# A change to a kernel

A Trainium2 kernel in raw Bass. Each change is traced through the code before it is run; then its result is given, and at the end why.

## The inputs

The reference program's inputs, by name, type and shape:

~~~text
L0_attn_a_x: float32 [2, 512, 256]
L0_attn_a_block_values: float32 [128, 64, 64, 16]
L0_attn_a_cols: int32 [128]
L0_attn_a_rows: int32 [128]
L0_attn_b_Wq: float32 [2048, 256]
L0_attn_b_Wk: float32 [512, 256]
L0_attn_b_Wv: float32 [512, 256]
L0_attn_b_Wo: float32 [256, 2048]
L0_attn_b_q_scale: float32 [128]
L0_attn_b_k_scale: float32 [128]
L0_ffn_gate_w: float32 [16, 256]
L0_ffn_w13: float32 [16, 352, 256]
L0_ffn_w2: float32 [16, 256, 176]
L0_ffn_sw13: float32 [704, 256]
L0_ffn_sw2: float32 [256, 352]
~~~

## The kernel

This version passes the check below. Parts that the changes do not touch are left out, as marked.

~~~python
from contextlib import ExitStack
import concourse.bass as bass
from concourse import mybir
F32 = mybir.dt.float32
F32R = mybir.dt.float32r
BF16 = mybir.dt.bfloat16
I32 = mybir.dt.int32
ALU = mybir.AluOpType
ACT = mybir.ActivationFunctionType
AX_X = mybir.AxisListType.X
P = 128
B, C, D = 2, 512, 256
NT = B * C // P
GC = C // P
KH = D // P
NBLK, BS, KS = 128, 64, 16
NCB = C // BS
NST = KS // 2
HO = BS // 2
XPITCH = 272
NE, EI, TOPK = 16, 176, 6
NRT = NE * EI // P
SI = 2 * EI
SHARED = (SI - 2 * P, P, P)
NSH = len(SHARED)
NTILE = NSH + NRT
HALF = B * C // 2
NH, NKV, HD = 16, 4, 128
REP = NH // NKV
NU = B * REP
NQ = C // P
POFF = [P * (j * (j + 1) // 2) for j in range(NQ + 1)]
TOFF = [P * sum(NQ - i for i in range(k)) for k in range(NQ + 1)]
LN_EPS = 1e-5
QK_EPS = 1e-6
MASKED = -1e30
def layernorm_engines(tag, ctx, nc, cm, pm, ps):
    sb = lambda n, s, d: ctx.enter_context(nc.sbuf_tensor(f"{tag}_{n}", s, d))
# ... lines 39 to 44 left out
    X = pm["X"]
# ... lines 46 to 63 left out
    def pool(g):
        g.wait_ge(s["var_ready"], 1)
        g.tensor_tensor(rstd[:], var_eps[:], pm["minus_half"][:, 0:NT], ALU.pow).then_inc(s["rstd_ready"], 1)
# ... lines 67 to 73 left out
    def scalar(a):
        for b in range(KH * 2):
            kh, half = b % KH, b // KH
            a.wait_ge(s["xt_ready"], b + 1)
            a.activation(xt_hi[:, kh, half * HALF:half * HALF + HALF], ps[b][:], ACT.Copy).then_inc(s["xt_hi_done"], 1)
    return xt_hi, xt_lo, s["xt_lo_done"], dict(vector=vector, pool=pool, tensor=tensor, scalar=scalar)
def conv_phase(nc, cm, pm, ps, ins, wconv):
    with ExitStack() as ctx:
        sb = lambda n, s, d: ctx.enter_context(nc.sbuf_tensor(f"cv_{n}", s, d))
# ... lines 83 to 93 left out
        ones = sb("ones", [P, 1], F32)
# ... lines 95 to 104 left out
        X = pm["X"]
        block = ctx.enter_context(nc.Block())
        BANKS = 4
        OB = HO // BANKS
        @block.sync
        def _(sp):
            sp.dma_start(colrow[:, 0:1], ins["cols"].rearrange("(n a) -> n a", a=1)).then_inc(s["cr_in"], 16)
            sp.dma_start(colrow[:, 1:2], ins["rows"].rearrange("(n a) -> n a", a=1)).then_inc(s["cr_in"], 16)
            for h in range(4):
                sp.dma_start(raw[h][:], wconv[h]).then_inc(raw_in[h], 16)
            with sp.Fori(1, NST // 2) as i:
                for h in range(4):
                    sp.wait_ge(s["summed"], i * 4 * BANKS + (h - 4 + 1) * BANKS)
                    sp.dma_start(raw[h][:], wconv[bass.ds(i * 4 + h, 1)].rearrange("a n f -> (a n) f"))\
                      .then_inc(raw_in[h], 16)
# ... lines 120 to 149 left out
        def _(g):
            g.iota(pair_iota[:], pattern=[[1, NCB * NCB]], base=0, channel_multiplier=0).then_inc(s["iota_done"], 1)
            g.memset(ones[:], 1.0).then_inc(s["const_done"], 1)
            g.memset(zeros[:], 0.0).then_inc(s["const_done"], 1)
            g.memset(pm["minus_half"][:], -0.5).then_inc(s["const_done"], 1)
            g.memset(pm["ident"][:], 0.0).then_inc(s["const_done"], 1)
            g.memset(pm["ident_b"][:], 0.0).then_inc(s["const_done"], 1)
            g.memset(pm["causal"][:], 0.0).then_inc(s["const_done"], 1)
            g.memset(xc_hi[:].bitcast(F32), 0.0).then_inc(s["pads_ready"], 1)
            g.memset(xc_lo[:].bitcast(F32), 0.0).then_inc(s["pads_ready"], 1)
            g.wait_ge(s["const_done"], 6)
            for m in (pm["ident"], pm["ident_b"]):
                g.affine_select(out=m[:], in_=m[:], compare_op=ALU.not_equal, fill=1.0, base=0,
                                pattern=[[-1, P]], channel_multiplier=1)
            g.affine_select(out=pm["causal"][:], in_=pm["causal"][:], compare_op=ALU.is_ge, fill=MASKED, base=0,
                            pattern=[[-1, P]], channel_multiplier=1)
            g.wait_ge(s["var_ready"], 1)
            g.tensor_tensor(rstd[:], var_eps[:], pm["minus_half"][:, 0:B * NCB], ALU.pow).then_inc(s["rstd_ready"], 1)
# ... lines 168 to 275 left out
def ffn_phase(nc, cm, pm, ps, ins, tag, out):
    with ExitStack() as ctx:
        sb = lambda n, s, d: ctx.enter_context(nc.sbuf_tensor(f"{tag}_{n}", s, d))
        xt_hi, xt_lo, xt_done, ln = layernorm_engines(tag, ctx, nc, cm, pm, ps)
        WC = KH * 2 * P
# ... lines 281 to 292 left out
        NEP = NE + 2
# ... lines 294 to 301 left out
        w_in = [cm(f"{tag}_w_in{i}") for i in range(2)]
        X = pm["X"]
        pg, pu, py = ps[0:2], ps[2:4], ps[4:8]
        block = ctx.enter_context(nc.Block())
        @block.sync
        def _(sp):
            sp.dma_start(gw[:], ins["gate_w"]).then_inc(s["gw_in"], 16)
            def load(m, slot, w13, w2, rows):
                sp.dma_start(wraw[slot][:, 0:KH * 2 * rows], w13).then_inc(w_in[slot], 16)
                sp.dma_start(wraw[slot][0:rows, WC:WC + D], w2).then_inc(w_in[slot], 16)
            r0 = 0
            for m, rows in enumerate(SHARED):
                if m >= 2:
                    sp.wait_ge(s["w2_lo_done"], m - 1)
                load(m, m % 2, ins[f"sw13_{m}"], ins["sw2"][r0:r0 + rows, :], rows)
                r0 += rows
            with sp.Fori(0, NRT // 2) as i:
                for u in range(2):
                    sp.wait_ge(s["w2_lo_done"], i * 2 + (NSH + u - 1))
                    load(None, (NSH + u) % 2, ins["w13"][bass.ds(i * 2 + u, 1)].rearrange("a p f -> (a p) f"),
                         ins["w2"][bass.ds(i * 2 + u, 1)].rearrange("a p f -> (a p) f"), P)
            if out is not None:
                for q in range(4):
                    sp.wait_ge(s["x_added"], q + 1)
                    b, g0 = divmod(2 * q, GC)
                    sp.dma_start(out[b].rearrange("(g p) t -> p g t", p=P)[:, g0:g0 + 2, :],
                                 X[:, 2 * q:2 * q + 2, :]).then_inc(s["out_done"], 16)
                sp.wait_ge(s["out_done"], 64)
        def weight_views(slot, rows):
            v13 = [x[slot][:, 0:KH * 2 * rows].rearrange("p (k g f) -> p k g f", k=KH, g=2) for x in (w_hi, w_lo)]
            v2 = [x[slot][0:rows, WC:WC + D] for x in (w_hi, w_lo)]
            return v13, v2
# ... lines 334 to 393 left out
            def scale(n, half):
                g.wait_ge(s["act_done"], n + 1)
                g.tensor_tensor(scaled[half][:], act[half][:], gate_rows[:, half * HALF:(half + 1) * HALF],
                                ALU.mult).then_inc(s["scaled_done"], 1)
# ... lines 398 to 423 left out
            def spread(x, n=NE):
                return x[:].unsqueeze(2).to_broadcast([P, NT, n])
# ... lines 426 to 498 left out
                v.tensor_tensor(dst, dst, py[q][:], ALU.add).then_inc(s["x_added"], 1)
# ... lines 500 to 561 left out
def attention_phase(nc, cm, pm, ps, ins):
    with ExitStack() as ctx:
        sb = lambda n, s, d: ctx.enter_context(nc.sbuf_tensor(f"at_{n}", s, d))
        xt_hi, xt_lo, xt_done, ln = layernorm_engines("at", ctx, nc, cm, pm, ps)
        GW = (REP + 2) * HD
        wraw = sb("wraw", [P, KH * GW], F32)
        wq_hi, wq_lo = sb("wq_hi", [P, KH, GW], F32R), sb("wq_lo", [P, KH, GW], F32R)
        oraw = sb("oraw", [P, REP * D], F32)
        wo_hi, wo_lo = sb("wo_hi", [P, REP, D], F32R), sb("wo_lo", [P, REP, D], F32R)
        scales, kq_scale = sb("scales", [P, 2], F32), sb("kq_scale", [P, 1], F32)
        ones = sb("ones", [P, 1], F32)
        ksum, ksum_eps, krs = sb("ksum", [P, NT], F32), sb("ksum_eps", [P, NT], F32), sb("krs", [P, NT], F32)
        ksq = sb("ksq", [P, NT, HD], F32)
        kn = sb("kn", [P, NT, HD], F32)
# ... lines 576 to 578 left out
        qsq = sb("qsq", [P, 2, C], F32)
        qsum, qrs = sb("qsum", [P, 2, NQ], F32), sb("qrs", [P, 2, NQ], F32)
        smax, sbias = sb("smax", [P, 2, NQ], F32), sb("sbias", [P, 2, NQ], F32)
        rsum, rrec = sb("rsum", [P, 2, NQ], F32), sb("rrec", [P, 2, NQ], F32)
        prob = sb("prob", [P, 2, POFF[NQ]], F32)
        pt_hi, pt_lo = sb("pt_hi", [P, 2, TOFF[NQ]], F32R), sb("pt_lo", [P, 2, TOFF[NQ]], F32R)
        ot_hi, ot_lo = sb("ot_hi", [P, NU, C], F32R), sb("ot_lo", [P, NU, C], F32R)
        s = {n: cm(f"at_{n}") for n in (
            "scale_in", "scale_ready", "ones_ready", "w_in", "o_in", "group_free", "wq_hi_done", "wq_lo_done",
            "wo_hi_done", "wo_lo_done", "kv_ready", "ksum_done", "ksum_eps_done", "krs_done", "kn_done", "kt_ready",
            "kt_hi_done", "kt_lo_done", "v_hi_done", "v_lo_done", "q_ready", "qsq_done", "qt_hi_done", "qt_lo_done",
            "qsum_ready", "qsum_done", "qrs_done", "s_ready", "max_done", "bias_done", "exp_done", "rec_done",
            "prob_done", "pt_ready", "pt_hi_done", "pt_lo_done", "o_ready", "ot_hi_done", "ot_lo_done", "y_ready",
            "x_added")}
        X = pm["X"]
        S_BANK = ((0, 0), (0, P), (1, 0), (2, 0))
        QSUM_COL = 3 * P
        Q_BANK, T_BANK, O_BANK, Y_BANK = 3, 4, 7, 4
        T_CUTS = (0, TOFF[1], TOFF[2], TOFF[4])
        block = ctx.enter_context(nc.Block())
        def steps_of(k):
            return (k if k < NU else None, k - 1 if 1 <= k <= NU else None, k - 2 if 2 <= k <= NU + 1 else None,
                    k + 1 if k + 1 < NU else None)
        @block.sync
        def _(sp):
            sp.dma_start(scales[:, 0:1], ins["q_scale"].rearrange("(d a) -> d a", a=1)).then_inc(s["scale_in"], 16)
            sp.dma_start(scales[:, 1:2], ins["k_scale"].rearrange("(d a) -> d a", a=1)).then_inc(s["scale_in"], 16)
            sp.dma_start(wraw[:], ins["wqkv"][0]).then_inc(s["w_in"], 16)
            sp.dma_start(oraw[:], ins["wo"][0]).then_inc(s["o_in"], 16)
            with sp.Fori(1, NKV) as g:
                sp.wait_ge(s["wq_lo_done"], g)
                sp.dma_start(wraw[:], ins["wqkv"][bass.ds(g, 1)].rearrange("a p f -> (a p) f")).then_inc(s["w_in"], 16)
                sp.wait_ge(s["wo_lo_done"], g)
                sp.dma_start(oraw[:], ins["wo"][bass.ds(g, 1)].rearrange("a p f -> (a p) f")).then_inc(s["o_in"], 16)
        @block.scalar
        def _(a):
            ln["scalar"](a)
            with a.Fori(0, NKV) as g:
                a.wait_ge(s["w_in"], g * 16 + 16)
                a.wait_ge(s["group_free"], g + 1)
                a.activation(wq_hi[:].rearrange("p k f -> p (k f)"), wraw[:], ACT.Copy).then_inc(s["wq_hi_done"], 1)
                a.wait_ge(s["o_in"], g * 16 + 16)
                a.activation(wo_hi[:].rearrange("p h d -> p (h d)"), oraw[:], ACT.Copy).then_inc(s["wo_hi_done"], 1)
                for q in range(4):
                    a.wait_ge(s["kv_ready"], g * 4 + (q + 1))
                    kv = ps[4 + q][:].rearrange("p (t f) -> p t f", t=2)
                    for j in range(2):
                        tt = 2 * q + j
                        a.activation(ksq[:, tt, :], kv[:, j, 0:HD], ACT.Square, accum_out=ksum[:, tt:tt + 1])\
                         .then_inc(s["ksum_done"], 1)
                    a.activation(v_hi[:, 2 * q:2 * q + 2, :], kv[:, :, HD:2 * HD], ACT.Copy).then_inc(s["v_hi_done"], 1)
                def query(u):
                    a.wait_ge(s["q_ready"], g * NU + (u + 1))
                    a.activation(qsq[:, u % 2, :], ps[Q_BANK][:], ACT.Square).then_inc(s["qsq_done"], 1)
                    a.activation(qt_hi[:, u % 2, :], ps[Q_BANK][:], ACT.Copy).then_inc(s["qt_hi_done"], 1)
                query(0)
                a.wait_ge(s["scale_ready"], 1)
                for b in range(B):
                    a.wait_ge(s["kt_ready"], g * B + (b + 1))
                    a.activation(kt_hi[:, b, :], ps[b][:], ACT.Copy, scale=kq_scale[:, 0:1]).then_inc(s["kt_hi_done"], 1)
                for k in range(NU + 2):
                    score, turn, value, ahead = steps_of(k)
                    if score is not None:
                        a.wait_ge(s["bias_done"], g * NU + (score + 1))
                        if score >= 2:
                            a.wait_ge(s["pt_ready"], g * 3 * NU + 3 * (score - 1))
                        for j in range(NQ):
                            bank, col = S_BANK[j]
                            n = P * (j + 1)
                            sl = score % 2
                            a.activation(prob[:, sl, POFF[j]:POFF[j + 1]], ps[bank][:, col:col + n], ACT.Exp,
                                         bias=sbias[:, sl, j:j + 1], scale=qrs[:, sl, j:j + 1],
                                         accum_out=rsum[:, sl, j:j + 1]).then_inc(s["exp_done"], 1)
                    if ahead is not None:
                        query(ahead)
                    if value is not None:
                        a.wait_ge(s["o_ready"], g * NU + (value + 1))
                        a.activation(ot_hi[:, value, :], ps[O_BANK][:], ACT.Copy).then_inc(s["ot_hi_done"], 1)
                    if turn is not None:
                        for c in range(3):
                            a.wait_ge(s["pt_ready"], g * 3 * NU + (3 * turn + c + 1))
                            n = T_CUTS[c + 1] - T_CUTS[c]
                            a.activation(pt_hi[:, turn % 2, T_CUTS[c]:T_CUTS[c + 1]], ps[T_BANK + c][:, 0:n], ACT.Copy)\
                             .then_inc(s["pt_hi_done"], 1)
        @block.gpsimd
        def _(p):
            p.memset(ones[:], 1.0).then_inc(s["ones_ready"], 1)
            ln["pool"](p)
            with p.Fori(0, NKV) as g:
                p.wait_ge(s["ksum_eps_done"], g + 1)
                p.tensor_tensor(krs[:], ksum_eps[:], pm["minus_half"][:, 0:NT], ALU.pow).then_inc(s["krs_done"], 1)
                for u in range(NU):
                    p.wait_ge(s["qsum_done"], g * NU + (u + 1))
                    p.tensor_tensor(qrs[:, u % 2, :], qsum[:, u % 2, :], pm["minus_half"][:, 0:NQ], ALU.pow)\
                     .then_inc(s["qrs_done"], 1)
                    if u == 0:
                        p.wait_ge(s["wo_hi_done"], g + 1)
                        p.tensor_tensor(wo_lo[:].rearrange("p h d -> p (h d)"), oraw[:],
                                        wo_hi[:].rearrange("p h d -> p (h d)").bitcast(F32), ALU.subtract)\
                         .then_inc(s["wo_lo_done"], 1)
        @block.vector
        def _(v):
            v.wait_ge(s["scale_in"], 32)
            v.tensor_tensor(kq_scale[:], scales[:, 0:1], scales[:, 1:2], ALU.mult).then_inc(s["scale_ready"], 1)
            ln["vector"](v)
            v.sem_inc(s["group_free"], 1)
            with v.Fori(0, NKV) as g:
                v.wait_ge(s["wq_hi_done"], g + 1)
                v.tensor_tensor(wq_lo[:].rearrange("p k f -> p (k f)"), wraw[:],
                                wq_hi[:].rearrange("p k f -> p (k f)").bitcast(F32), ALU.subtract)\
                 .then_inc(s["wq_lo_done"], 1)
                v.wait_ge(s["ksum_done"], g * NT + NT)
                v.tensor_scalar(ksum_eps[:], ksum[:], 1.0 / HD, QK_EPS, ALU.mult, ALU.add).then_inc(s["ksum_eps_done"], 1)
                for q in range(4):
                    v.wait_ge(s["v_hi_done"], g * 4 + (q + 1))
                    kv = ps[4 + q][:].rearrange("p (t f) -> p t f", t=2)
                    v.tensor_tensor(v_lo[:, 2 * q:2 * q + 2, :], kv[:, :, HD:2 * HD],
                                    v_hi[:, 2 * q:2 * q + 2, :].bitcast(F32), ALU.subtract).then_inc(s["v_lo_done"], 1)
                v.wait_ge(s["krs_done"], g + 1)
                for tt in range(NT):
                    kv = ps[4 + tt // 2][:].rearrange("p (t f) -> p t f", t=2)
                    v.tensor_scalar(kn[:, tt, :], kv[:, tt % 2, 0:HD], krs[:, tt:tt + 1], None, ALU.mult)\
                     .then_inc(s["kn_done"], 1)
                def query_low(u):
                    v.wait_ge(s["qt_hi_done"], g * NU + (u + 1))
                    v.tensor_tensor(qt_lo[:, u % 2, :], ps[Q_BANK][:], qt_hi[:, u % 2, :].bitcast(F32), ALU.subtract)\
                     .then_inc(s["qt_lo_done"], 1)
                def query_sum(u):
                    v.wait_ge(s["qsum_ready"], g * NU + (u + 1))
                    v.tensor_scalar(qsum[:, u % 2, :], ps[1][:, QSUM_COL:QSUM_COL + NQ], HD * QK_EPS, None, ALU.add)\
                     .then_inc(s["qsum_done"], 1)
                query_low(0)
                for b in range(B):
                    v.wait_ge(s["kt_hi_done"], g * B + (b + 1))
                    v.scalar_tensor_tensor(out=kt_lo[:, b, :], in0=ps[b][:], scalar=kq_scale[:, 0:1],
                                           in1=kt_hi[:, b, :].bitcast(F32), op0=ALU.mult, op1=ALU.subtract)\
                     .then_inc(s["kt_lo_done"], 1)
                query_sum(0)
                for k in range(NU + 2):
                    score, turn, value, ahead = steps_of(k)
                    if score is not None:
                        sl = score % 2
                        v.wait_ge(s["s_ready"], g * NU + (score + 1))
                        for j in range(NQ):
                            bank, col = S_BANK[j]
                            v.tensor_reduce(smax[:, sl, j:j + 1], ps[bank][:, col:col + P * (j + 1)], AX_X, ALU.max)\
                             .then_inc(s["max_done"], 1)
                        v.wait_ge(s["max_done"], g * NU * NQ + NQ * (score + 1))
                        v.wait_ge(s["qrs_done"], g * NU + (score + 1))
                        v.scalar_tensor_tensor(out=sbias[:, sl, :], in0=smax[:, sl, :], scalar=-1.0,
                                               in1=qrs[:, sl, :], op0=ALU.mult, op1=ALU.mult)\
                         .then_inc(s["bias_done"], 1)
                    if ahead is not None:
                        query_low(ahead)
                    if value is not None:
                        v.wait_ge(s["ot_hi_done"], g * NU + (value + 1))
                        v.tensor_tensor(ot_lo[:, value, :], ps[O_BANK][:], ot_hi[:, value, :].bitcast(F32),
                                        ALU.subtract).then_inc(s["ot_lo_done"], 1)
                    if ahead is not None:
                        query_sum(ahead)
                    if score is not None:
                        sl = score % 2
                        v.wait_ge(s["exp_done"], g * NU * NQ + NQ * (score + 1))
                        v.reciprocal(rrec[:, sl, :], rsum[:, sl, :]).then_inc(s["rec_done"], 1)
                        v.wait_ge(s["rec_done"], g * NU + (score + 1))
                        for j in range(NQ):
                            pj = prob[:, sl, POFF[j]:POFF[j + 1]]
                            v.tensor_scalar(pj, pj, rrec[:, sl, j:j + 1], None, ALU.mult).then_inc(s["prob_done"], 1)
                    if turn is not None:
                        for c in range(3):
                            v.wait_ge(s["pt_hi_done"], g * 3 * NU + (3 * turn + c + 1))
                            n = T_CUTS[c + 1] - T_CUTS[c]
                            dst = slice(T_CUTS[c], T_CUTS[c + 1])
                            v.tensor_tensor(pt_lo[:, turn % 2, dst], ps[T_BANK + c][:, 0:n],
                                            pt_hi[:, turn % 2, dst].bitcast(F32), ALU.subtract)\
                             .then_inc(s["pt_lo_done"], 1)
                for q in range(4):
                    v.wait_ge(s["y_ready"], g * 4 + (q + 1))
                    dst = X[:, 2 * q:2 * q + 2, :].rearrange("p t d -> p (t d)")
                    v.tensor_tensor(dst, dst, ps[Y_BANK + q][:], ALU.add).then_inc(s["x_added"], 1)
                v.wait_ge(s["x_added"], g * 4 + 4)
                v.sem_inc(s["group_free"], 1)
        @block.tensor
        def _(t):
            ln["tensor"](t)
            t.wait_ge(xt_done, 4)
            t.wait_ge(s["ones_ready"], 1)
            def triple(dst, lhs, rhs, start, stop):
                (lh, ll), (rh, rl) = lhs, rhs
                for q, (l, r) in enumerate(((lh, rh), (ll, rh), (lh, rl))):
                    m = t.matmul(dst, l, r, start=start and q == 0, stop=stop and q == 2)
                return m
            with t.Fori(0, NKV) as g:
                t.wait_ge(s["wq_lo_done"], g + 1)
                t.wait_ge(s["group_free"], g + 1)
                for q in range(4):
                    for j in range(2):
                        tok = slice((2 * q + j) * P, (2 * q + j + 1) * P)
                        for k in range(KH):
                            m = triple(ps[4 + q][:, j * 2 * HD:(j + 1) * 2 * HD],
                                       (xt_hi[:, k, tok], xt_lo[:, k, tok]),
                                       (wq_hi[:, k, REP * HD:GW], wq_lo[:, k, REP * HD:GW]), k == 0, k == KH - 1)
                    m.then_inc(s["kv_ready"], 1)
                def query(u):
                    b, h = divmod(u, REP)
                    if u >= 1:
                        t.wait_ge(s["qt_lo_done"], g * NU + u)
                    tok = slice(b * C, (b + 1) * C)
                    col = slice(h * HD, (h + 1) * HD)
                    for k in range(KH):
                        m = triple(ps[Q_BANK][:], (wq_hi[:, k, col], wq_lo[:, k, col]),
                                   (xt_hi[:, k, tok], xt_lo[:, k, tok]), k == 0, k == KH - 1)
                    m.then_inc(s["q_ready"], 1)
                def query_sum(u):
                    t.wait_ge(s["qsq_done"], g * NU + (u + 1))
                    if u >= 1:
                        t.wait_ge(s["exp_done"], g * NU * NQ + NQ * u)
                    for j in range(NQ):
                        m = t.matmul(ps[1][:, QSUM_COL + j:QSUM_COL + j + 1], qsq[:, u % 2, j * P:(j + 1) * P],
                                     ones[:, 0:1], start=True, stop=True)
                    m.then_inc(s["qsum_ready"], 1)
                def scores(u):
                    b, sl = u // REP, u % 2
                    t.wait_ge(s["qt_lo_done"], g * NU + (u + 1))
                    if u >= 1:
                        t.wait_ge(s["exp_done"], g * NU * NQ + NQ * u)
                    t.wait_ge(s["qsum_done"], g * NU + (u + 1))
                    for j in range(NQ):
                        bank, col = S_BANK[j]
                        q = slice(j * P, (j + 1) * P)
                        n = P * (j + 1)
                        triple(ps[bank][:, col:col + n], (qt_hi[:, sl, q], qt_lo[:, sl, q]),
                               (kt_hi[:, b, 0:n], kt_lo[:, b, 0:n]), True, False)
                        m = t.matmul(ps[bank][:, col + n - P:col + n], pm["ident_b"][:], pm["causal"][:],
                                     start=False, stop=True)
                    m.then_inc(s["s_ready"], 1)
                def transposes(u):
                    sl = u % 2
                    t.wait_ge(s["prob_done"], g * NU * NQ + NQ * (u + 1))
                    if u >= 1:
                        t.wait_ge(s["pt_lo_done"], g * 3 * NU + 3 * u)
                    for i in range(NQ):
                        bank = T_BANK + min(i, 2)
                        base = TOFF[i] - T_CUTS[min(i, 2)]
                        for j in range(i, NQ):
                            c = base + (j - i) * P
                            p0 = POFF[j] + i * P
                            m = t.transpose(ps[bank][:, c:c + P], prob[:, sl, p0:p0 + P], pm["ident"][:])
                        if i != 2:
                            m.then_inc(s["pt_ready"], 1)
                def values(u):
                    b, sl = u // REP, u % 2
                    t.wait_ge(s["pt_lo_done"], g * 3 * NU + 3 * (u + 1))
                    t.wait_ge(s["v_lo_done"], g * 4 + 4)
                    if u >= 1:
                        t.wait_ge(s["ot_lo_done"], g * NU + u)
                    for i in range(NQ):
                        src = slice(TOFF[i], TOFF[i + 1])
                        m = triple(ps[O_BANK][:, i * P:C], (v_hi[:, b * NQ + i, :], v_lo[:, b * NQ + i, :]),
                                   (pt_hi[:, sl, src], pt_lo[:, sl, src]), i == 0, i == NQ - 1)
                    m.then_inc(s["o_ready"], 1)
                query(0)
                t.wait_ge(s["kn_done"], g * NT + NT)
                for b in range(B):
                    for j in range(NQ):
                        m = t.transpose(ps[b][:, j * P:(j + 1) * P], kn[:, b * NQ + j, :], pm["ident"][:])
                    m.then_inc(s["kt_ready"], 1)
                t.wait_ge(s["qsq_done"], g * NU + 1)
                t.wait_ge(s["kt_lo_done"], g * B + B)
                for j in range(NQ):
                    m = t.matmul(ps[1][:, QSUM_COL + j:QSUM_COL + j + 1], qsq[:, 0, j * P:(j + 1) * P],
                                 ones[:, 0:1], start=True, stop=True)
                m.then_inc(s["qsum_ready"], 1)
                for k in range(NU + 2):
                    score, turn, value, ahead = steps_of(k)
                    if score is not None:
                        scores(score)
                    if value is not None:
                        values(value)
                    if ahead is not None:
                        query(ahead)
                    if turn is not None:
                        transposes(turn)
                    if ahead is not None:
                        query_sum(ahead)
                t.wait_ge(s["ot_lo_done"], g * NU + NU)
                t.wait_ge(s["wo_lo_done"], g + 1)
                for q in range(4):
                    for j in range(2):
                        tt = 2 * q + j
                        b, g0 = divmod(tt, NQ)
                        tok = slice(g0 * P, (g0 + 1) * P)
                        for h in range(REP):
                            m = triple(ps[Y_BANK + q][:, j * D:(j + 1) * D],
                                       (ot_hi[:, b * REP + h, tok], ot_lo[:, b * REP + h, tok]),
                                       (wo_hi[:, h, :], wo_lo[:, h, :]), h == 0, h == REP - 1)
                    m.then_inc(s["y_ready"], 1)
def build(nc, ins, out):
    with ExitStack() as ctx:
        cm = lambda n: ctx.enter_context(nc.semaphore(n))
        sb = lambda n, s, d: ctx.enter_context(nc.sbuf_tensor(n, s, d))
        ps = [ctx.enter_context(nc.psum_tensor(f"bank{i}", [P, 512], F32)) for i in range(8)]
        pm = {
            "X": sb("X", [P, NT, D], F32),
            "ident": sb("ident", [P, P], F32),
            "ident_b": sb("ident_b", [P, P], BF16),
            "causal": sb("causal", [P, P], BF16),
            "minus_half": sb("minus_half", [P, B * NCB], F32),
        }
        conv_phase(nc, cm, pm, ps, ins, ins["wconv"])
        ffn_phase(nc, cm, pm, ps, ins, "f1", None)
        attention_phase(nc, cm, pm, ps, ins)
        ffn_phase(nc, cm, pm, ps, ins, "f2", out)
def kernel(**inputs):
# ... lines 893 to 922 left out
    for name, value in layouts.items():
        value = np.ascontiguousarray(value)
        arrays[f"in_{name}"] = value
        ins[name] = nc.dram_tensor(f"in_{name}", value.shape, mybir.dt.from_np(value.dtype), kind="ExternalInput").ap()
    out = nc.dram_tensor("out", (B, C, D), F32, kind="ExternalOutput").ap()
# ... lines 928 to 930 left out
~~~

## The check

Each version is built for the chip and then run in the instruction-level simulator with its race detector on. The run must end, and the outputs must be finite and agree with the reference within bounds. A version can fail by a data race, a semaphore race, a deadlock, NaN or inf, wrong values, a read of memory that it has not written, or a refusal by the build. The simulator fills memory that was never written with NaN and refuses most reads of bytes that still belong to an earlier tile. The race detector takes semaphore waits and drains, with what follows from them, as order. Queue order serves between TensorE's matmuls and transposes, except in the row-tile case below; on another engine it does not order a compute instruction's write after an earlier compute instruction's read, whatever the distance. It also counts as data races, when nothing orders them, two engines on one PSUM bank and 32-partition quadrant, reads included; two matmuls from different row tiles of one tiling mode into one bank and quadrant; and two Pool instructions in which different Q7 cores both read or both write the same 16 partitions, the cores being counted from each operand's start partition. A wait on an engine's compute instruction covers its earlier compute instructions. Most reads of SBUF or PSUM bytes last written under another tensor's name are refused, padding included.

## Change 1, to the kernel above

~~~diff
--- before.py
+++ after.py
@@ -584,12 +584,11 @@
         pt_hi, pt_lo = sb("pt_hi", [P, 2, TOFF[NQ]], F32R), sb("pt_lo", [P, 2, TOFF[NQ]], F32R)
         ot_hi, ot_lo = sb("ot_hi", [P, NU, C], F32R), sb("ot_lo", [P, NU, C], F32R)
         s = {n: cm(f"at_{n}") for n in (
-            "scale_in", "scale_ready", "ones_ready", "w_in", "o_in", "group_free", "wq_hi_done", "wq_lo_done",
+            "scale_in", "scale_ready", "ones_ready", "w_in", "o_in", "acc_free", "wq_hi_done", "wq_lo_done",
             "wo_hi_done", "wo_lo_done", "kv_ready", "ksum_done", "ksum_eps_done", "krs_done", "kn_done", "kt_ready",
             "kt_hi_done", "kt_lo_done", "v_hi_done", "v_lo_done", "q_ready", "qsq_done", "qt_hi_done", "qt_lo_done",
             "qsum_ready", "qsum_done", "qrs_done", "s_ready", "max_done", "bias_done", "exp_done", "rec_done",
-            "prob_done", "pt_ready", "pt_hi_done", "pt_lo_done", "o_ready", "ot_hi_done", "ot_lo_done", "y_ready",
-            "x_added")}
+            "prob_done", "pt_ready", "pt_hi_done", "pt_lo_done", "o_ready", "ot_hi_done", "ot_lo_done", "y_ready")}
         X = pm["X"]
         S_BANK = ((0, 0), (0, P), (1, 0), (2, 0))
         QSUM_COL = 3 * P
@@ -597,7 +596,7 @@
         T_CUTS = (0, TOFF[1], TOFF[2], TOFF[4])
         block = ctx.enter_context(nc.Block())
         def steps_of(k):
-            return (k if k < NU else None, k - 1 if 1 <= k <= NU else None, k - 2 if 2 <= k <= NU + 1 else None,
+            return (k if k < NU else None, k - 1 if 1 <= k <= NU else None, k - 2 if 2 <= k <= NU else None,
                     k + 1 if k + 1 < NU else None)
         @block.sync
         def _(sp):
@@ -612,43 +611,49 @@
                 sp.dma_start(oraw[:], ins["wo"][bass.ds(g, 1)].rearrange("a p f -> (a p) f")).then_inc(s["o_in"], 16)
         @block.scalar
         def _(a):
-            ln["scalar"](a)
-            with a.Fori(0, NKV) as g:
+            def round_weights(g, reuse):
                 a.wait_ge(s["w_in"], g * 16 + 16)
-                a.wait_ge(s["group_free"], g + 1)
+                if reuse:
+                    a.wait_ge(s["q_ready"], g * NU)
                 a.activation(wq_hi[:].rearrange("p k f -> p (k f)"), wraw[:], ACT.Copy).then_inc(s["wq_hi_done"], 1)
-                a.wait_ge(s["o_in"], g * 16 + 16)
-                a.activation(wo_hi[:].rearrange("p h d -> p (h d)"), oraw[:], ACT.Copy).then_inc(s["wo_hi_done"], 1)
+            def square_keys(g):
                 for q in range(4):
                     a.wait_ge(s["kv_ready"], g * 4 + (q + 1))
-                    kv = ps[4 + q][:].rearrange("p (t f) -> p t f", t=2)
+                    kv = ps[q][:].rearrange("p (t f) -> p t f", t=2)
                     for j in range(2):
                         tt = 2 * q + j
                         a.activation(ksq[:, tt, :], kv[:, j, 0:HD], ACT.Square, accum_out=ksum[:, tt:tt + 1])\
                          .then_inc(s["ksum_done"], 1)
+            def round_values(g):
+                for q in range(4):
+                    kv = ps[q][:].rearrange("p (t f) -> p t f", t=2)
                     a.activation(v_hi[:, 2 * q:2 * q + 2, :], kv[:, :, HD:2 * HD], ACT.Copy).then_inc(s["v_hi_done"], 1)
+            def group(g, last):
                 def query(u):
                     a.wait_ge(s["q_ready"], g * NU + (u + 1))
                     a.activation(qsq[:, u % 2, :], ps[Q_BANK][:], ACT.Square).then_inc(s["qsq_done"], 1)
                     a.activation(qt_hi[:, u % 2, :], ps[Q_BANK][:], ACT.Copy).then_inc(s["qt_hi_done"], 1)
                 query(0)
-                a.wait_ge(s["scale_ready"], 1)
                 for b in range(B):
                     a.wait_ge(s["kt_ready"], g * B + (b + 1))
                     a.activation(kt_hi[:, b, :], ps[b][:], ACT.Copy, scale=kq_scale[:, 0:1]).then_inc(s["kt_hi_done"], 1)
-                for k in range(NU + 2):
+                for k in range(NU + 1):
                     score, turn, value, ahead = steps_of(k)
                     if score is not None:
-                        a.wait_ge(s["bias_done"], g * NU + (score + 1))
-                        if score >= 2:
-                            a.wait_ge(s["pt_ready"], g * 3 * NU + 3 * (score - 1))
-                        for j in range(NQ):
+                        sl = score % 2
+                        for j in reversed(range(NQ)):
+                            if j % 2:
+                                a.wait_ge(s["bias_done"], g * 2 * NU + (2 * score + (NQ - j + 1) // 2))
                             bank, col = S_BANK[j]
                             n = P * (j + 1)
-                            sl = score % 2
                             a.activation(prob[:, sl, POFF[j]:POFF[j + 1]], ps[bank][:, col:col + n], ACT.Exp,
                                          bias=sbias[:, sl, j:j + 1], scale=qrs[:, sl, j:j + 1],
                                          accum_out=rsum[:, sl, j:j + 1]).then_inc(s["exp_done"], 1)
+                    if k == 1:
+                        a.wait_ge(s["o_in"], g * 16 + 16)
+                        a.wait_ge(s["acc_free"], g * 4 + 4)
+                        a.activation(wo_hi[:].rearrange("p h d -> p (h d)"), oraw[:], ACT.Copy)\
+                         .then_inc(s["wo_hi_done"], 1)
                     if ahead is not None:
                         query(ahead)
                     if value is not None:
@@ -660,45 +665,68 @@
                             n = T_CUTS[c + 1] - T_CUTS[c]
                             a.activation(pt_hi[:, turn % 2, T_CUTS[c]:T_CUTS[c + 1]], ps[T_BANK + c][:, 0:n], ACT.Copy)\
                              .then_inc(s["pt_hi_done"], 1)
+                    if k == NU - 1 and not last:
+                        round_weights(g + 1, True)
+                if not last:
+                    square_keys(g + 1)
+                a.wait_ge(s["o_ready"], g * NU + NU)
+                a.activation(ot_hi[:, NU - 1, :], ps[O_BANK][:], ACT.Copy).then_inc(s["ot_hi_done"], 1)
+                if not last:
+                    round_values(g + 1)
+            ln["scalar"](a)
+            round_weights(0, False)
+            square_keys(0)
+            round_values(0)
+            a.wait_ge(s["scale_ready"], 1)
+            with a.Fori(0, NKV - 1) as g:
+                group(g, False)
+            group(NKV - 1, True)
         @block.gpsimd
         def _(p):
             p.memset(ones[:], 1.0).then_inc(s["ones_ready"], 1)
             ln["pool"](p)
-            with p.Fori(0, NKV) as g:
+            def key_factors(g):
                 p.wait_ge(s["ksum_eps_done"], g + 1)
                 p.tensor_tensor(krs[:], ksum_eps[:], pm["minus_half"][:, 0:NT], ALU.pow).then_inc(s["krs_done"], 1)
+            def group(g, last):
                 for u in range(NU):
                     p.wait_ge(s["qsum_done"], g * NU + (u + 1))
                     p.tensor_tensor(qrs[:, u % 2, :], qsum[:, u % 2, :], pm["minus_half"][:, 0:NQ], ALU.pow)\
                      .then_inc(s["qrs_done"], 1)
-                    if u == 0:
+                    if u == 2:
                         p.wait_ge(s["wo_hi_done"], g + 1)
                         p.tensor_tensor(wo_lo[:].rearrange("p h d -> p (h d)"), oraw[:],
                                         wo_hi[:].rearrange("p h d -> p (h d)").bitcast(F32), ALU.subtract)\
                          .then_inc(s["wo_lo_done"], 1)
+                if not last:
+                    key_factors(g + 1)
+            key_factors(0)
+            with p.Fori(0, NKV - 1) as g:
+                group(g, False)
+            group(NKV - 1, True)
         @block.vector
         def _(v):
-            v.wait_ge(s["scale_in"], 32)
-            v.tensor_tensor(kq_scale[:], scales[:, 0:1], scales[:, 1:2], ALU.mult).then_inc(s["scale_ready"], 1)
-            ln["vector"](v)
-            v.sem_inc(s["group_free"], 1)
-            with v.Fori(0, NKV) as g:
+            def low_weights(g):
                 v.wait_ge(s["wq_hi_done"], g + 1)
                 v.tensor_tensor(wq_lo[:].rearrange("p k f -> p (k f)"), wraw[:],
                                 wq_hi[:].rearrange("p k f -> p (k f)").bitcast(F32), ALU.subtract)\
                  .then_inc(s["wq_lo_done"], 1)
+            def key_sums(g):
                 v.wait_ge(s["ksum_done"], g * NT + NT)
-                v.tensor_scalar(ksum_eps[:], ksum[:], 1.0 / HD, QK_EPS, ALU.mult, ALU.add).then_inc(s["ksum_eps_done"], 1)
+                v.tensor_scalar(ksum_eps[:], ksum[:], 1.0 / HD, QK_EPS, ALU.mult, ALU.add)\
+                 .then_inc(s["ksum_eps_done"], 1)
+            def keys_and_values(g):
+                v.wait_ge(s["krs_done"], g + 1)
+                for tt in range(NT):
+                    kv = ps[tt // 2][:].rearrange("p (t f) -> p t f", t=2)
+                    v.tensor_scalar(kn[:, tt, :], kv[:, tt % 2, 0:HD], krs[:, tt:tt + 1], None, ALU.mult)\
+                     .then_inc(s["kn_done"], 1)
                 for q in range(4):
                     v.wait_ge(s["v_hi_done"], g * 4 + (q + 1))
-                    kv = ps[4 + q][:].rearrange("p (t f) -> p t f", t=2)
+                    kv = ps[q][:].rearrange("p (t f) -> p t f", t=2)
                     v.tensor_tensor(v_lo[:, 2 * q:2 * q + 2, :], kv[:, :, HD:2 * HD],
                                     v_hi[:, 2 * q:2 * q + 2, :].bitcast(F32), ALU.subtract).then_inc(s["v_lo_done"], 1)
-                v.wait_ge(s["krs_done"], g + 1)
-                for tt in range(NT):
-                    kv = ps[4 + tt // 2][:].rearrange("p (t f) -> p t f", t=2)
-                    v.tensor_scalar(kn[:, tt, :], kv[:, tt % 2, 0:HD], krs[:, tt:tt + 1], None, ALU.mult)\
-                     .then_inc(s["kn_done"], 1)
+            def group(g, last):
                 def query_low(u):
                     v.wait_ge(s["qt_hi_done"], g * NU + (u + 1))
                     v.tensor_tensor(qt_lo[:, u % 2, :], ps[Q_BANK][:], qt_hi[:, u % 2, :].bitcast(F32), ALU.subtract)\
@@ -707,6 +735,18 @@
                     v.wait_ge(s["qsum_ready"], g * NU + (u + 1))
                     v.tensor_scalar(qsum[:, u % 2, :], ps[1][:, QSUM_COL:QSUM_COL + NQ], HD * QK_EPS, None, ALU.add)\
                      .then_inc(s["qsum_done"], 1)
+                def output_low(u):
+                    v.wait_ge(s["ot_hi_done"], g * NU + (u + 1))
+                    v.tensor_tensor(ot_lo[:, u, :], ps[O_BANK][:], ot_hi[:, u, :].bitcast(F32),
+                                    ALU.subtract).then_inc(s["ot_lo_done"], 1)
+                def transposed_low(u):
+                    for c in range(3):
+                        v.wait_ge(s["pt_hi_done"], g * 3 * NU + (3 * u + c + 1))
+                        n = T_CUTS[c + 1] - T_CUTS[c]
+                        dst = slice(T_CUTS[c], T_CUTS[c + 1])
+                        v.tensor_tensor(pt_lo[:, u % 2, dst], ps[T_BANK + c][:, 0:n],
+                                        pt_hi[:, u % 2, dst].bitcast(F32), ALU.subtract)\
+                         .then_inc(s["pt_lo_done"], 1)
                 query_low(0)
                 for b in range(B):
                     v.wait_ge(s["kt_hi_done"], g * B + (b + 1))
@@ -714,50 +754,61 @@
                                            in1=kt_hi[:, b, :].bitcast(F32), op0=ALU.mult, op1=ALU.subtract)\
                      .then_inc(s["kt_lo_done"], 1)
                 query_sum(0)
-                for k in range(NU + 2):
+                for k in range(NU + 1):
                     score, turn, value, ahead = steps_of(k)
                     if score is not None:
                         sl = score % 2
-                        v.wait_ge(s["s_ready"], g * NU + (score + 1))
-                        for j in range(NQ):
+                        for j in reversed(range(NQ)):
                             bank, col = S_BANK[j]
+                            v.wait_ge(s["s_ready"], g * NU * NQ + (NQ * score + NQ - j))
                             v.tensor_reduce(smax[:, sl, j:j + 1], ps[bank][:, col:col + P * (j + 1)], AX_X, ALU.max)\
                              .then_inc(s["max_done"], 1)
-                        v.wait_ge(s["max_done"], g * NU * NQ + NQ * (score + 1))
-                        v.wait_ge(s["qrs_done"], g * NU + (score + 1))
-                        v.scalar_tensor_tensor(out=sbias[:, sl, :], in0=smax[:, sl, :], scalar=-1.0,
-                                               in1=qrs[:, sl, :], op0=ALU.mult, op1=ALU.mult)\
-                         .then_inc(s["bias_done"], 1)
-                    if ahead is not None:
-                        query_low(ahead)
+                            if j == NQ - 1:
+                                v.wait_ge(s["qrs_done"], g * NU + (score + 1))
+                            if j % 2 == 0:
+                                v.wait_ge(s["max_done"], g * NU * NQ + (NQ * score + NQ - j))
+                                v.scalar_tensor_tensor(out=sbias[:, sl, j:j + 2], in0=smax[:, sl, j:j + 2],
+                                                       scalar=-1.0, in1=qrs[:, sl, j:j + 2], op0=ALU.mult,
+                                                       op1=ALU.mult).then_inc(s["bias_done"], 1)
                     if value is not None:
-                        v.wait_ge(s["ot_hi_done"], g * NU + (value + 1))
-                        v.tensor_tensor(ot_lo[:, value, :], ps[O_BANK][:], ot_hi[:, value, :].bitcast(F32),
-                                        ALU.subtract).then_inc(s["ot_lo_done"], 1)
-                    if ahead is not None:
-                        query_sum(ahead)
+                        transposed_low(value)
                     if score is not None:
-                        sl = score % 2
                         v.wait_ge(s["exp_done"], g * NU * NQ + NQ * (score + 1))
                         v.reciprocal(rrec[:, sl, :], rsum[:, sl, :]).then_inc(s["rec_done"], 1)
                         v.wait_ge(s["rec_done"], g * NU + (score + 1))
                         for j in range(NQ):
                             pj = prob[:, sl, POFF[j]:POFF[j + 1]]
                             v.tensor_scalar(pj, pj, rrec[:, sl, j:j + 1], None, ALU.mult).then_inc(s["prob_done"], 1)
-                    if turn is not None:
-                        for c in range(3):
-                            v.wait_ge(s["pt_hi_done"], g * 3 * NU + (3 * turn + c + 1))
-                            n = T_CUTS[c + 1] - T_CUTS[c]
-                            dst = slice(T_CUTS[c], T_CUTS[c + 1])
-                            v.tensor_tensor(pt_lo[:, turn % 2, dst], ps[T_BANK + c][:, 0:n],
-                                            pt_hi[:, turn % 2, dst].bitcast(F32), ALU.subtract)\
-                             .then_inc(s["pt_lo_done"], 1)
+                    if ahead is not None:
+                        query_low(ahead)
+                    if value is not None:
+                        output_low(value)
+                    if ahead is not None:
+                        query_sum(ahead)
+                    if k == NU - 1 and not last:
+                        low_weights(g + 1)
+                transposed_low(NU - 1)
+                if not last:
+                    key_sums(g + 1)
+                output_low(NU - 1)
+                if not last:
+                    keys_and_values(g + 1)
                 for q in range(4):
                     v.wait_ge(s["y_ready"], g * 4 + (q + 1))
                     dst = X[:, 2 * q:2 * q + 2, :].rearrange("p t d -> p (t d)")
-                    v.tensor_tensor(dst, dst, ps[Y_BANK + q][:], ALU.add).then_inc(s["x_added"], 1)
-                v.wait_ge(s["x_added"], g * 4 + 4)
-                v.sem_inc(s["group_free"], 1)
+                    v.tensor_tensor(dst, dst, ps[Y_BANK + q][:], ALU.add).then_inc(s["acc_free"], 1)
+            v.wait_ge(s["scale_in"], 32)
+            v.tensor_tensor(kq_scale[:], scales[:, 0:1], scales[:, 1:2], ALU.mult).then_inc(s["scale_ready"], 1)
+            ln["vector"](v)
+            v.sem_inc(s["acc_free"], 4)
+            low_weights(0)
+            key_sums(0)
+            keys_and_values(0)
+            with v.Fori(0, NKV - 1) as g:
+                v.wait_ge(s["acc_free"], g * 4 + 4)
+                group(g, False)
+            v.wait_ge(s["acc_free"], 4 * NKV)
+            group(NKV - 1, True)
         @block.tensor
         def _(t):
             ln["tensor"](t)
@@ -768,17 +819,21 @@
                 for q, (l, r) in enumerate(((lh, rh), (ll, rh), (lh, rl))):
                     m = t.matmul(dst, l, r, start=start and q == 0, stop=stop and q == 2)
                 return m
-            with t.Fori(0, NKV) as g:
+            def keys_and_values(g, reuse):
                 t.wait_ge(s["wq_lo_done"], g + 1)
-                t.wait_ge(s["group_free"], g + 1)
+                if reuse:
+                    t.wait_ge(s["exp_done"], g * NU * NQ)
+                    t.wait_ge(s["qt_lo_done"], g * NU)
+                    t.wait_ge(s["qsum_done"], g * NU)
                 for q in range(4):
                     for j in range(2):
                         tok = slice((2 * q + j) * P, (2 * q + j + 1) * P)
                         for k in range(KH):
-                            m = triple(ps[4 + q][:, j * 2 * HD:(j + 1) * 2 * HD],
+                            m = triple(ps[q][:, j * 2 * HD:(j + 1) * 2 * HD],
                                        (xt_hi[:, k, tok], xt_lo[:, k, tok]),
                                        (wq_hi[:, k, REP * HD:GW], wq_lo[:, k, REP * HD:GW]), k == 0, k == KH - 1)
                     m.then_inc(s["kv_ready"], 1)
+            def group(g, last):
                 def query(u):
                     b, h = divmod(u, REP)
                     if u >= 1:
@@ -792,7 +847,7 @@
                 def query_sum(u):
                     t.wait_ge(s["qsq_done"], g * NU + (u + 1))
                     if u >= 1:
-                        t.wait_ge(s["exp_done"], g * NU * NQ + NQ * u)
+                        t.wait_ge(s["exp_done"], g * NU * NQ + (NQ * (u - 1) + 2))
                     for j in range(NQ):
                         m = t.matmul(ps[1][:, QSUM_COL + j:QSUM_COL + j + 1], qsq[:, u % 2, j * P:(j + 1) * P],
                                      ones[:, 0:1], start=True, stop=True)
@@ -800,25 +855,26 @@
                 def scores(u):
                     b, sl = u // REP, u % 2
                     t.wait_ge(s["qt_lo_done"], g * NU + (u + 1))
-                    if u >= 1:
-                        t.wait_ge(s["exp_done"], g * NU * NQ + NQ * u)
-                    t.wait_ge(s["qsum_done"], g * NU + (u + 1))
-                    for j in range(NQ):
+                    for j in reversed(range(NQ)):
                         bank, col = S_BANK[j]
+                        if u >= 1 and j >= 1:
+                            done = NQ * (u - 1) + (NQ if j == 1 else NQ - j)
+                            t.wait_ge(s["exp_done"], g * NU * NQ + done)
+                        if j == 2:
+                            t.wait_ge(s["qsum_done"], g * NU + (u + 1))
                         q = slice(j * P, (j + 1) * P)
                         n = P * (j + 1)
                         triple(ps[bank][:, col:col + n], (qt_hi[:, sl, q], qt_lo[:, sl, q]),
                                (kt_hi[:, b, 0:n], kt_lo[:, b, 0:n]), True, False)
-                        m = t.matmul(ps[bank][:, col + n - P:col + n], pm["ident_b"][:], pm["causal"][:],
-                                     start=False, stop=True)
-                    m.then_inc(s["s_ready"], 1)
+                        t.matmul(ps[bank][:, col + n - P:col + n], pm["ident_b"][:], pm["causal"][:],
+                                 start=False, stop=True).then_inc(s["s_ready"], 1)
                 def transposes(u):
                     sl = u % 2
                     t.wait_ge(s["prob_done"], g * NU * NQ + NQ * (u + 1))
-                    if u >= 1:
-                        t.wait_ge(s["pt_lo_done"], g * 3 * NU + 3 * u)
                     for i in range(NQ):
                         bank = T_BANK + min(i, 2)
+                        if u >= 1 and i < 3:
+                            t.wait_ge(s["pt_lo_done"], g * 3 * NU + (3 * (u - 1) + i + 1))
                         base = TOFF[i] - T_CUTS[min(i, 2)]
                         for j in range(i, NQ):
                             c = base + (j - i) * P
@@ -828,51 +884,60 @@
                             m.then_inc(s["pt_ready"], 1)
                 def values(u):
                     b, sl = u // REP, u % 2
-                    t.wait_ge(s["pt_lo_done"], g * 3 * NU + 3 * (u + 1))
-                    t.wait_ge(s["v_lo_done"], g * 4 + 4)
                     if u >= 1:
                         t.wait_ge(s["ot_lo_done"], g * NU + u)
                     for i in range(NQ):
+                        if i < 3:
+                            t.wait_ge(s["pt_lo_done"], g * 3 * NU + (3 * u + i + 1))
                         src = slice(TOFF[i], TOFF[i + 1])
                         m = triple(ps[O_BANK][:, i * P:C], (v_hi[:, b * NQ + i, :], v_lo[:, b * NQ + i, :]),
                                    (pt_hi[:, sl, src], pt_lo[:, sl, src]), i == 0, i == NQ - 1)
                     m.then_inc(s["o_ready"], 1)
+                t.wait_ge(s["kn_done"], g * NT + NT)
+                t.wait_ge(s["v_lo_done"], g * 4 + 4)
                 query(0)
-                t.wait_ge(s["kn_done"], g * NT + NT)
                 for b in range(B):
                     for j in range(NQ):
                         m = t.transpose(ps[b][:, j * P:(j + 1) * P], kn[:, b * NQ + j, :], pm["ident"][:])
                     m.then_inc(s["kt_ready"], 1)
-                t.wait_ge(s["qsq_done"], g * NU + 1)
                 t.wait_ge(s["kt_lo_done"], g * B + B)
-                for j in range(NQ):
-                    m = t.matmul(ps[1][:, QSUM_COL + j:QSUM_COL + j + 1], qsq[:, 0, j * P:(j + 1) * P],
-                                 ones[:, 0:1], start=True, stop=True)
-                m.then_inc(s["qsum_ready"], 1)
-                for k in range(NU + 2):
+                query_sum(0)
+                for k in range(NU + 1):
                     score, turn, value, ahead = steps_of(k)
                     if score is not None:
                         scores(score)
+                    if ahead is not None:
+                        query(ahead)
+                    if k == 1:
+                        t.wait_ge(s["acc_free"], g * 4 + 4)
                     if value is not None:
                         values(value)
-                    if ahead is not None:
-                        query(ahead)
                     if turn is not None:
                         transposes(turn)
                     if ahead is not None:
                         query_sum(ahead)
-                t.wait_ge(s["ot_lo_done"], g * NU + NU)
+                if not last:
+                    keys_and_values(g + 1, True)
+                values(NU - 1)
                 t.wait_ge(s["wo_lo_done"], g + 1)
                 for q in range(4):
+                    b, j0 = divmod(2 * q, NQ)
+                    t.wait_ge(s["ot_lo_done"], g * NU + (REP * (b + 1)))
+                    if q == 0:
+                        t.wait_ge(s["pt_lo_done"], g * 3 * NU + 3 * NU)
+                    if q == 3:
+                        t.wait_ge(s["ot_lo_done"], g * NU + NU)
                     for j in range(2):
-                        tt = 2 * q + j
-                        b, g0 = divmod(tt, NQ)
-                        tok = slice(g0 * P, (g0 + 1) * P)
+                        tok = slice((j0 + j) * P, (j0 + j + 1) * P)
                         for h in range(REP):
                             m = triple(ps[Y_BANK + q][:, j * D:(j + 1) * D],
                                        (ot_hi[:, b * REP + h, tok], ot_lo[:, b * REP + h, tok]),
                                        (wo_hi[:, h, :], wo_lo[:, h, :]), h == 0, h == REP - 1)
                     m.then_inc(s["y_ready"], 1)
+            keys_and_values(0, False)
+            with t.Fori(0, NKV - 1) as g:
+                group(g, False)
+            group(NKV - 1, True)
 def build(nc, ins, out):
     with ExitStack() as ctx:
         cm = lambda n: ctx.enter_context(nc.semaphore(n))
~~~

### Trace

1. The diff in order.
 - Semaphores: `group_free` and `x_added` go, `acc_free` arrives.
 - `steps_of` ends value steps at k = NU, and the loops run NU + 1 trips.
 - Scalar: weight rounding, `square_keys` and `round_values` are split out. K/V moves from banks 4-7 to banks 0-3. The exps run with j = 3..0 and wait twice on `bias_done`; the `pt_ready` wait goes. `wo_hi` is written at k == 1.
 - Pool: `wo_lo` moves to u == 2, and `key_factors(g + 1)` runs at the end of a group.
 - Vector: `kn` now precedes `v_lo`, maxima are taken per j, the bias comes in two halves, and `transposed_low` lags one step more.
 - Tensor: `keys_and_values` goes to banks 0-3, `s_ready` is per j, waits are finer, and queries precede values.
 - The last group is peeled off the loops.

2. Counts. `s_ready` rises 4 per score, 32 per group; the Vector wait `g * NU * NQ + (NQ * score + NQ - j)` gives 1,2,3,4 for score 0, 5..8 for score 1 and 29..32 for score 7. `bias_done` rises 2 per score; Scalar waits for 1 at j=3 and 2 at j=1 of score 0, and 15 and 16 at score 7. `acc_free` starts at 4, so group 0 passes `g * 4 + 4` = 4 and group 3 needs 16, which is 4 + 12. These agree.

3. Does dropping the exp's `pt_ready` wait expose `prob`? Exp(2) overwrites slot 0, read by `transposes(0)`. Tensor issues transposes(0) at k=1, before scores(2). Exp(2) at j=3 waits for the first bias half, which follows the Vector wait on `s_ready` 9. A wait on a Tensor instruction covers its earlier ones, so transposes(0) is over. The same chain carries exp(7) against transposes(5).

4. Small buffers. `smax` and `sbias` slot u%2 were read by bias(u-2) and exp(u-2); Vector waited for all of exp(u-2) before its reciprocal. `qrs` is rewritten after `qsum_done` u+1, which Vector reaches after exp(u-1). `qsq` slot (u+1)%2 was read by query_sum(u-1), which precedes query(u+1) on Tensor, and Scalar waits for that query's `q_ready`. All ordered.

5. First K/V trip, group 0. Tensor writes ps[0]..ps[3] and increments `kv_ready` 1..4. Scalar runs `square_keys(0)`: eight Square activations, `ksum_done` = 8. It goes straight on to `round_values(0)`, which has no wait: `a.activation(v_hi[:, 2 * q:2 * q + 2, :], kv[:, :, HD:2 * HD], ACT.Copy)` reads ps[0], ps[1], ps[2], ps[3].

6. What does Vector do meanwhile? `key_sums(0)` waits for `ksum_done` 8. Pool computes `krs`. Then `keys_and_values(0)` does `v.wait_ge(s["krs_done"], g + 1)` and reads `kv[:, tt % 2, 0:HD]` from `ps[tt // 2]`, tt = 0..7, again banks 0..3. Its `v.wait_ge(s["v_hi_done"], g * 4 + (q + 1))` comes only after all eight `kn` instructions. The question is whether anything orders the `kn` read of ps[0] against the `v_hi` read of ps[0].

7. Tested: `krs_done` 1 follows `ksum_eps_done` 1, which follows `ksum_done` 8, which covers Scalar through its eighth Square. The `v_hi` copies come after that Square, so the chain does not reach them. In the other direction, Scalar waits for nothing from Vector before these copies. For all of q = 0..3 the Scalar and Vector reads of one bank, all 128 partitions, are unordered. The Trainium skill's PSUM page says two engines on one bank and quadrant collide even when both only read, at disjoint columns too. The check counts that as a data race. The old code waited for each `v_hi_done` in the `v_lo` loop before reaching `kn`; moving `kn` first lost that cover.

8. Scores, first trip. `S_BANK` puts j=0 at bank 0 columns 0-127 and j=1 at bank 0 columns 128-383; j=2 is bank 1, j=3 bank 2. Tensor order is j=3,2,1,0. After j=1 it increments `s_ready` to 3 and goes on to j=0 with no wait, since the guard is `if u >= 1 and j >= 1`.

9. Vector at j=1 waits for `s_ready` 3 and reduces `ps[0][:, 128:384]`. The j=0 matmuls writing `ps[0][:, 0:128]` need not be over; only `s_ready` 4 says so, and Vector takes that wait afterwards. This is a second unordered pair, a Tensor write against a Vector read in bank 0. It recurs for each score (at score 7, `s_ready` 31 against the matmuls that raise it to 32). Old code raised `s_ready` once after j=0.

10. Scalar and Vector in the score banks: can exp j=3 on bank 2 meet a Vector reduce? Vector is then on bank 0 for j=1,0, a different bank. Exp j=1 waits for the second bias half, which follows both bank 0 reduces, so that pair is closed.

11. Query sums in bank 1: `exp_done` at `NQ * (u - 1) + 2` covers exp j=3 and j=2 of u-1, the bank 1 reader, so the QSUM columns are written after it. scores(u) at j=2 additionally waits for `qsum_done` u+1, so Vector's read of those columns is over.

12. Could a hang come first? At k=7 Scalar's `round_weights(1)` waits for `q_ready` 8, raised by query(7) at k=6, and `w_in` 32, whose DMA needs only `wq_lo_done` 1. Vector's `low_weights(1)` then lets Tensor's `keys_and_values(1, True)` go after k=8. values(7) needs `pt_lo_done` 24, from `transposed_low(7)`, fed by Scalar's k=8 copies. `round_values(1)` follows `o_ready` 8, and Tensor issues values(7) without any wait on `v_hi`. `wo_hi` at k=1 needs `o_in` 16 and `acc_free` 4, both met, and Pool at u=2 has its input. No cycle appears.

13. Banks 4-7 at the turn of a group: Tensor waits for `acc_free` `g * 4 + 4` at k == 1 before transposes(0), so the Y adds are over. Y q=0 waits for `pt_lo_done` 24, q=3 for `ot_lo_done` 8, covering banks 4-6 and 7.

14. `layernorm_engines` is partly left out; both faults lie wholly in printed lines after it. No new tensor or large space is added. The earliest fault is the `kn` reads against the `v_hi` copies in group 0, with no ordering path on any schedule; the bank 0 score fault follows it. The forecast is a data race by PSUM bank conflict.

Verdict before the run: it fails with a data race (chance of passing: 3 in 100).

### Result

The version failed with a data race.

~~~text
PsumBankConflict: PSUM bank conflict (core 0): DVE READ(bank0) and the earlier Activation READ(bank0) both use PSUM bank 0, partitions 0-31, and nothing orders them: the earlier instruction is Activation instruction #243 and engine DVE is only synchronized with Activation instructions through #242.
Prior Instruction I-2399 : ACT Activation out=[dt.float32r@at_v_hi_set:[[1024, 128], [1, 256]]] in=[dt.float32@bank0_set+128:[[512, 128], [256, 2], [1, 128]], 0, 1, 0] func=ActivationFunctionType.Copy  update:S[at_v_hi_done]++1
Current Instruction I-2979 : DVE TensorScalarPtr wait:S[at_krs_done]>=1 out=[dt.float32@at_kn_set:[[1024, 128], [1, 128]]] in=[dt.float32@bank0_set:[[512, 128], [1, 128]], dt.float32@at_krs_set:[[8, 128], [1, 1]]] op0=AluOpType.mult reverse0=False op1=AluOpType.bypass reverse1=False apply_transpose=False is_tensor_scalar_addr=False is_scalar_tensor_tensor=False is_tensor_tensor_scan=False negate_second_output=False  update:S[at_kn_done]++1
~~~

## Trying a fix

Step 7 found it: Activation #243 is the q = 0 `v_hi` copy; DVE's `kn` read holds cover only through #242, the eighth Square. Each `kn` pair needs its bank's `v_hi_done` first. Step 9's bank 0 slip is mended too: maxima j = 1 must await j = 0's `s_ready`.

~~~diff
--- before.py
+++ after.py
@@ -719,4 +719,6 @@
                 v.wait_ge(s["krs_done"], g + 1)
                 for tt in range(NT):
+                    if tt % 2 == 0:
+                        v.wait_ge(s["v_hi_done"], g * 4 + (tt // 2 + 1))
                     kv = ps[tt // 2][:].rearrange("p (t f) -> p t f", t=2)
                     v.tensor_scalar(kn[:, tt, :], kv[:, tt % 2, 0:HD], krs[:, tt:tt + 1], None, ALU.mult)\
@@ -761,5 +763,5 @@
                         for j in reversed(range(NQ)):
                             bank, col = S_BANK[j]
-                            v.wait_ge(s["s_ready"], g * NU * NQ + (NQ * score + NQ - j))
+                            v.wait_ge(s["s_ready"], g * NU * NQ + (NQ * score + (NQ - j if j > 1 else NQ)))
                             v.tensor_reduce(smax[:, sl, j:j + 1], ps[bank][:, col:col + P * (j + 1)], AX_X, ALU.max)\
                              .then_inc(s["max_done"], 1)
~~~

Each `kn` pair now follows the Scalar copy from its bank, and both bank 0 maxima follow the last score matmul; the score waits become 1, 2, 4, 4. No cycle arises: `round_values` needs only `o_ready`, and j = 0 on Tensor needs nothing from the j = 1 maximum. The remaining risk is a third unordered pair, or the dropped final wait on the X adds at the block's end, which rests on code not printed. Chance of passing: 84 in 100.

The patched version passed the check.

The pass confirms that, with both hunks in, the check finds no race; neither hunk was tested alone, and the patched version was not run on a chip. The patch cures both faults and keeps `kn` ahead of `v_lo`. It gives up the overlap of the j = 1 maximum with the j = 0 matmuls. The forecast's "`round_values` needs only `o_ready`" is loose to the point of false: in the loop it also follows `kv_ready`, waited for in `square_keys`, and group 0 has no `o_ready` wait before it. The risk it named at the block's end rests on code not printed, and the passing run met no fault there.

## Why change 1 failed

The deciding rule is in the Trainium skill's PSUM page: ScalarE and VectorE reads of one bank and quadrant at the same time collide, even at disjoint columns, raise an error and mostly return wrong data. Before the change, the four `v_hi_done` waits of the `v_lo` loop stood ahead of `kn`, and `s_ready` rose once per score, behind all four score blocks. A chip is harmed when the two accesses overlap in time; the failing version was not run there.

The trace in hindsight. Steps 5 to 7 decided it, naming the exact pair. Step 9 is loose where it says "Old code raised `s_ready` once after j=0"; taken as directly after that block, it is wrong. The old loop was `for j in range(NQ)` with the increment after it, so it came after j=3, still behind all four blocks. The second fault of steps 8 and 9 stands in the code of the failing version; the patched version closes it, but no run shows that fault alone. The patched version's run also bears out step 12's finding of no cycle, in the simulator.

To carry over. When a change reorders two loops on one engine that read or write the same PSUM banks and 32-partition quadrants as another engine, check which waits stood in the loop that used to come first. When a semaphore is split into per-block increments, check whether two blocks share a bank and quadrant.
